# A change to a kernel

A Trainium2 kernel in raw Bass. Each change is traced through the code before it is run; then its result is given, and at the end why.

## The inputs

From the reference program:

~~~python
kernel_name = 'mk_hybrid_d1_jaxref_r8_65fd55'
~~~

The reference program's inputs, by name, type and shape:

~~~text
L0_attn_a_x: float32 [4, 1024, 128]
L0_attn_a_conv_w: float32 [128, 1, 4]
L0_attn_a_conv_b: float32 [128]
L0_attn_a_qk_w: float32 [256, 128]
L0_attn_a_v_w: float32 [256, 128]
L0_attn_a_g_w: float32 [256, 128]
L0_attn_a_g_b: float32 [256]
L0_attn_a_o_w: float32 [128, 256]
L0_attn_a_ln_g: float32 [128]
L0_attn_a_ln_b: float32 [128]
L0_attn_a_freqs: float32 [16, 16]
L0_attn_a_gamma: float32 [16, 1, 1]
L0_attn_b_Wq: float32 [128, 128]
L0_attn_b_Wk: float32 [128, 128]
L0_attn_b_Wv: float32 [128, 128]
L0_attn_b_Wo: float32 [128, 128]
L0_ffn_wqkv: float32 [2, 128, 1536]
L0_ffn_q_scale: float32 [2, 64]
L0_ffn_k_scale: float32 [2, 64]
L0_ffn_wo: float32 [2, 512, 128]
L0_ffn_ln_g: float32 [2, 128]
L0_ffn_ln_b: float32 [2, 128]
L0_ffn_w1: float32 [2, 128, 682]
L0_ffn_b1: float32 [2, 682]
L0_ffn_w2: float32 [2, 341, 128]
L0_ffn_b2: float32 [2, 128]
~~~

## The kernel

This version passes the check below. Parts that the changes do not touch are left out, as marked.

~~~python
import math
from contextlib import ExitStack
import concourse.bass as bass
from concourse import mybir
P = 128
NB, T = 4, 1024
NT = T // P
PAD = 4
EPS = 1e-5
F32 = mybir.dt.float32
BF16 = mybir.dt.bfloat16
ALU = mybir.AluOpType
ACT = mybir.ActivationFunctionType
AX_X = mybir.AxisListType.X
DEPTH = 2
NH, DH = 8, 64
INNER = NH * DH
NPAIR = NH // 2
WIN = 64
WK = P + WIN
HID_DIM = P * 4 * 2 // 3
NHC = 3
# ... lines 23 to 28 left out
CT = 2
TABLES = 1 + 10 * CT + 1
BH, BD = 16, 8
BG = 4
NG = NB * BH // BG
PARTS = 3
KS9 = PARTS * PARTS * BD
VCOLS = 32
RING = 3
# ... lines 38 to 40 left out
class Count:
    def __init__(self, sem, per, credit=0):
        self.sem, self.per, self.credit = sem, per, credit
    def at(self, g, k):
        return g * self.per + (self.credit + k)
def allocators(nc, ctx, prefix):
    def sb(name, shape, dt=F32):
        return ctx.enter_context(nc.sbuf_tensor(prefix + name, shape, dt))
    def ps(name, shape, dt=F32):
        return ctx.enter_context(nc.psum_tensor(prefix + name, shape, dt))
    def sem(name):
        return nc.alloc_semaphore(prefix + name)
# ... lines 53 to 55 left out
        self.keep, self.chunks, self.banks = keep, chunks, banks
        self.dst, self.rs, self.sq = dst, rs, sq
        self.s_centred = sem("n_centred")
        self.s_squared = sem("n_squared")
        self.s_copied = sem("n_copied")
        self.s_var = sem("n_var")
        self.s_ln = sem("n_ln")
        self.s_rstd = sem("n_rstd")
        self.s_out = sem("n_out")
    def tensor(self, pe, source, ready=None):
        for c in range(self.chunks + 1):
            if c < self.chunks:
                if ready:
                    ready(pe, c)
                if c >= 2:
                    pe.wait_ge(self.s_copied, c - 1)
                pe.matmul(self.banks[c % 2][:, :], self.keep["centre"][:, :], source(c),
                          start=True, stop=True).then_inc(self.s_centred, 1)
            if c >= 1:
                v = c - 1
                pe.wait_ge(self.s_squared, v + 1)
                if v >= 2:
                    pe.wait_ge(self.s_ln, v - 1)
                pe.matmul(self.banks[2 + v % 2][:, :], self.keep["mean"][:, :], self.sq[:, v % 2, :],
                          start=True, stop=True).then_inc(self.s_var, 1)
    def scalar(self, act):
        for c in range(self.chunks + 1):
            if c < self.chunks:
                act.wait_ge(self.s_copied, c + 1)
                if c >= 2:
                    act.wait_ge(self.s_var, c - 1)
                act.activation(self.sq[:, c % 2, :], self.dst(c), ACT.Square).then_inc(self.s_squared, 1)
            if c >= 1:
                v = c - 1
                act.wait_ge(self.s_var, v + 1)
                act.activation(self.rs(v), self.banks[2 + v % 2][:, :], ACT.Ln,
                               bias=self.keep["eps"][:, :]).then_inc(self.s_ln, 1)
        for c in range(self.chunks):
            act.wait_ge(self.s_ln, self.chunks)
            act.activation(self.rs(c), self.rs(c), ACT.Exp, scale=-0.5).then_inc(self.s_rstd, 1)
    def vector(self, dve):
        for c in range(self.chunks):
            dve.wait_ge(self.s_centred, c + 1)
            dve.tensor_copy(self.dst(c), self.banks[c % 2][:, :]).then_inc(self.s_copied, 1)
        for c in range(self.chunks):
            dve.wait_ge(self.s_squared, self.chunks)
            dve.wait_ge(self.s_rstd, c + 1)
            dve.tensor_tensor(self.dst(c), self.dst(c), self.rs(c), ALU.mult).then_inc(self.s_out, 1)
def half_columns(buffer, pad=0):
    return lambda c: buffer[:, c // 2, pad + c % 2 * 512:pad + (c % 2 + 1) * 512]
def ffn_stage(nc, d, keep, stage):
    X, ident, identb = keep["X"], keep["ident"], keep["identb"]
    with nc.cleanup_on_exit(), ExitStack() as ctx:
        sb, ps, sem = allocators(nc, ctx, f"ffn{stage}_")
# ... lines 110 to 117 left out
        QS = sb("QS", [P, DEPTH, 2, DH])
        rope = sb("rope", [P, DEPTH, 2, NT, 2, DH])
# ... lines 120 to 125 left out
        T1 = sb("T1", [P, 2, NH, DH])
        T2 = sb("T2", [P, 2, NH, DH])
# ... lines 128 to 132 left out
        NM = sb("NM", [P, 2, 2, NPAIR])
# ... lines 134 to 136 left out
        PT = sb("PT", [P, 2, NPAIR, P])
# ... lines 138 to 143 left out
        s_set, s_qkv, s_qkv1, s_mlp_w, s_wo, s_w2, s_bias, s_folded, s_w1, s_rope, s_rope1, s_scaled, s_zero = (
            sem(n) for n in ("set", "qkv", "qkv1", "mlp_w", "wo", "w2", "bias", "folded", "w1", "rope", "rope1",
                             "rope_scaled", "zero"))
        n_centred, n_squared, n_var, n_ln, n_rstd, n_out = (
            sem(n) for n in ("n_centred", "n_squared", "n_var", "n_ln", "n_rstd", "n_out"))
# ... lines 149 to 152 left out
        turned, qt, kt, v_mm, v_read = (sem(n) for n in ("turned", "qt", "kt", "v_mm", "v_read"))
        scores, negmax, probs, rden, normed = (
# ... lines 155 to 158 left out
        gelu, hid, u, u_edge, sq2, lnvar, rstd, hn, ynext, x_added = (
# ... lines 160 to 168 left out
        def mlp_at(i, phase):
# ... lines 170 to 173 left out
            at, lag = ahead[phase]
            if phase == "w2" and g - lag == LAST - 1:
                at = 2
# ... lines 177 to 252 left out
        def _(pe):
# ... lines 254 to 269 left out
            def fold_bias():
                pe.wait_ge(s_mlp_w, 16 * 3)
                pe.wait_ge(n_ln, EARLY)
                for l in range(DEPTH):
                    for h in range(2):
                        for j in range(NHC):
                            at = (l * 2 + h) * NHC + j
# ... lines 277 to 313 left out
            def score(x):
# ... lines 315 to 321 left out
                for w in range(2):
                    for e in range(2):
                        rows = slice(e * DH, (e + 1) * DH)
# ... lines 325 to 327 left out
                for p in range(NPAIR):
                    for w in range(2):
                        b, low, high = keys(x, w)
                        for e in range(2):
                            rows = slice(e * DH, (e + 1) * DH)
# ... lines 333 to 465 left out
        def _(act):
# ... lines 467 to 484 left out
            def exps(x, e):
# ... lines 486 to 490 left out
                for p in range(NPAIR):
                    last = act.activation(PB[:, x % 2, e, p, :], s_ps[:, e, p * P:(p + 1) * P], ACT.Exp,
                                          bias=NM[:, x % 2, e, p:p + 1],
# ... lines 494 to 501 left out
            for i in STEPS:
                g = mlp_at(i, "gate2")
                if g is not None:
# ... lines 505 to 508 left out
                    for n, j in enumerate((1, 0, 2)):
                        act.wait_ge(gate_mm, 3 * g + n + 1)
                        act.activation(G[:, j, :], mlp_bank(g, 1, j), ACT.Gelu,
                                       bias=B1[:, g // NT, 1, j:j + 1]).then_inc(gelu, 1)
# ... lines 513 to 740 left out
def attn_a_stage(nc, d, keep):
    X, ident = keep["X"], keep["ident"]
    with nc.cleanup_on_exit(), ExitStack() as ctx:
        sb, ps, sem = allocators(nc, ctx, "attn_a_")
        XIN = sb("XIN", [P, NB, T])
        XN = sb("XN", [P, NB, PAD + T])
        Wq, Wv, Wg = sb("Wq", [P, CT, P]), sb("Wv", [P, CT, P]), sb("Wg", [P, CT, P])
# ... lines 748 to 771 left out
        s_gamma, s_pos, s_ident, s_shared, s_w = (sem(n) for n in ("gamma", "pos", "ident", "shared", "w"))
        s_x = [sem(f"x{b}") for b in range(NB)]
        s_set, s_gp, s_tab, s_turns, s_trig, s_sin = (sem(n) for n in ("set", "gp", "tab", "turns", "trig", "sin"))
# ... lines 775 to 777 left out
        xt, xe, n_centred, n_squared, n_var, n_ln, n_rstd, n_out = (
# ... lines 779 to 783 left out
        kcos, v_mm, av, avg, summed, out_ready = (sem(n) for n in ("kcos", "v_mm", "av", "avg", "summed", "out_ready"))
        o_mm, e_squared, e_var, e_ln, e_rstd, e_gained, e_added = (
            sem(n) for n in ("o_mm", "e_squared", "e_var", "e_ln", "e_rstd", "e_gained", "e_added"))
        NCH = NB * T // 512
# ... lines 788 to 942 left out
        def _(act):
# ... lines 944 to 972 left out
            def square(n):
                for h in range(2):
                    act.wait_ge(qk_mm, 2 * n + h + 1)
                    if n >= 2:
                        act.wait_ge(ss_mm, 2 * (n - 2) + h + 1)
                    act.activation(SQ[:, n % 2, h, :], qk_ps[:, h, :], ACT.Square).then_inc(squared, 1)
# ... lines 979 to 1058 left out
        def _(dve):
# ... lines 1060 to 1071 left out
            at = 1
# ... lines 1073 to 1100 left out
            def decays(c):
# ... lines 1102 to 1104 left out
                dve.scalar_tensor_tensor(out=rdecay[:, c, :], in0=residue, scalar=2.0, in1=rdecay[:, c, :],
                                         op0=ALU.subtract, op1=ALU.mult).then_inc(s_newton, 1)
                dve.wait_ge(s_newton, c + 1)
                dve.scalar_tensor_tensor(out=decay[:, c, :], in0=rdecay[:, c, :], scalar=-1.0, in1=decay[:, c, :],
                                         op0=ALU.mult, op1=ALU.mult).then_inc(s_dr, 1)
                dve.wait_ge(s_dr, c + 1)
                dve.scalar_tensor_tensor(out=rdecay[:, c, 1:T], in0=rdecay[:, c, 1:T], scalar=-1.0,
                                         in1=decay1[:, c, 0:T - 1], op0=ALU.mult, op1=ALU.mult).then_inc(s_ratio, 1)
            def norm_out(k):
                dve.wait_ge(n_rstd, k + 1)
                dve.tensor_tensor(XN[:, k // 2, PAD + k % 2 * 512:PAD + (k % 2 + 1) * 512], qk_ps[:, k % 2, :],
                                  nrs[:, k % 2, :], ALU.mult).then_inc(n_out, 1)
            def convolve(b):
                tap = lambda j: XN[:, b, PAD - 3 + j:PAD - 3 + j + T]
                dve.wait_ge(s_tap, b + 1)
                for j in range(3):
                    if j:
                        dve.wait_ge(conv, 3 * b + j)
                    dve.scalar_tensor_tensor(out=XC[:, b, :], in0=tap(j), scalar=cw[:, j:j + 1], in1=XC[:, b, :],
                                             op0=ALU.mult, op1=ALU.add).then_inc(conv, 1)
            def e_output(j):
# ... lines 1126 to 1128 left out
                dve.scalar_tensor_tensor(out=gained[:, :], in0=e_bank(j, 0), scalar=lg[:, 0:1], in1=ers[:, j % 2, :],
                                         op0=ALU.mult, op1=ALU.mult).then_inc(e_gained, 1)
                dve.wait_ge(e_gained, j + 1)
                x = X[:, half(j)]
                dve.scalar_tensor_tensor(out=x, in0=gained[:, :], scalar=lb[:, 0:1], in1=x,
                                         op0=ALU.add, op1=ALU.add).then_inc(e_added, 1)
            angles(0)
            for b in range(NB):
                norm_out(2 * b)
                norm_out(2 * b + 1)
                if b == 0:
                    angles(1)
                    dve.wait_ge(s_w, 16 * N_W)
# ... lines 1142 to 1144 left out
            for w in WINDOWS:
                if w < NU:
# ... lines 1147 to 1156 left out
                    dve.tensor_tensor(A[:, :], cos[:, c, :], Q[:, PAD - 1:PAD - 1 + T], ALU.add).then_inc(kcos, 1)
                if w < NU:
                    dve.wait_ge(kcos, n + 1)
                    dve.wait_ge(v_mm, n + 1)
                    a = A[:, :].rearrange("p (h t) -> p h t", h=2)
                    dve.tensor_tensor(a, v_ps[:, :, :], a, ALU.mult).then_inc(av, 1)
# ... lines 1163 to 1166 left out
                    dve.tensor_tensor(A[:, :], A[:, :], G[:, n % 4, :], ALU.mult).then_inc(avg, 1)
                for j in e_norm_at(w):
                    e_output(j)
                if w < NU:
                    dve.wait_ge(avg, n + 1)
                    dve.wait_ge(s_ratio, c + 1)
                    dve.tensor_tensor_scan(M[:, :], rdecay[:, c, :], A[:, :], 0.0, ALU.mult, ALU.add).then_inc(summed, 1)
# ... lines 1174 to 1176 left out
                    dve.tensor_tensor(OUT[:, b % 2, c, :], M[:, :], Q[:, PAD:PAD + T], ALU.mult).then_inc(out_ready, 1)
# ... lines 1178 to 1180 left out
def wait(eng, sem, value):
    if not isinstance(value, int) or value > 0:
        eng.wait_ge(sem, value)
def attn_b_stage(nc, d, keep):
    X = keep["X"]
# ... lines 1186 to 1198 stand in the diff
        QS = sb("QS", [KS9 + PARTS, RING, BG, T], BF16)
        KS = sb("KS", [KS9 + PARTS, RING, BG, T], BF16)
        NX = sb("NX", [P, 2, 2, BG, NT])
        NM = sb("NM", [P, 2, BG * NT])
        NP = sb("NP", [P, 2, PARTS, BG * NT], BF16)
        NR = sb("NR", [P, 2, BG * NT])
        zeros = sb("zeros", [P, BG * NT])
        MT = sb("MT", [PARTS * BG * NT, 2, P], BF16)
        PT = sb("PT", [P, 2, BG, T])
        OS = sb("OS", [P, 2, T])
        OA, DA = rope[:, 0:2, :], rope[:, 2:4, :]
        s1_ps = [ps(f"s1_{i}", [P, 512]) for i in range(2)]
# ... lines 1211 to 1225 stand in the diff
        s1_mm, s1_read, maxima, parts = sem("s1_mm"), sem("s1_read"), sem("maxima"), sem("parts")
# ... lines 1227 to 1233 stand in the diff
        def max_group(n, slot):
            m = n + 1 if slot < MAX_SPLIT else n + 2
            return m if 0 <= m < NG else None
        def max_units(slot):
            i = MAX_TILES[slot]
            return [(i, c, g, pack) for c in range(i // 4 + 1) for g, pack in max_heads(i, c)]
# ... lines 1240 to 1264 left out
        def last_max(m):
            i, c, g, pack = max_units(MAX_SPLIT - 1)[-1]
# ... lines 1267 to 1314 stand in the diff
                    sp.dma_start(OA[to, b % 2, cols], OS[32 * g:32 * g + BD, n % 2, cols])\
                      .then_inc(s_back[half][n % 2], 16)
                    sp.dma_start(DA[to, b % 2, cols], OS[32 * g + BD:32 * g + 2 * BD, n % 2, cols])\
                      .then_inc(s_back[half][n % 2], 16)
            def rows(m):
# ... lines 1320 to 1359 stand in the diff
                width = hi - lo
                bank = s1_ps[k % 2]
                wait(pe, s1_read, k - 1)
                diagonal = hi == (i + 1) * P
                if diagonal:
                    at = bank[:, 0:pack * width].rearrange("p (q w) -> p q w", q=pack)[:, :, width - P:width]
# ... lines 1366 to 1372 left out
            def turn_unit(m):
# ... lines 1374 to 1376 left out
                pe.matmul(s1_ps[k % 2][0:PARTS * BG * NT, 0:P], NP[:, m % 2, :, :].rearrange("p a i -> p (a i)"),
                          keep["identb"][:, :], start=True, stop=True).then_inc(s1_mm, 1)
            def exp_unit(n, j, g, pack):
                k = s2_at[n, j, g]
                width = T - j * P
# ... lines 1382 to 1387 stand in the diff
                for q in range(0, pack, each):
                    at = bank[:, q * pitch:q * pitch + each * min(pitch, 512)]\
                        .rearrange("p (q w) -> p q w", q=each)[:, :, 0:P]
                    pe.matmul(at, keep["identb"][:, :], causal[:, 1:2, :].broadcast_to([P, each, P]), start=True,
                              stop=True)
                for q in range(pack):
                    for lo in range(0, width, 512):
                        hi = min(width, lo + 512)
                        last = pe.matmul(bank[:, q * pitch + lo:q * pitch + hi],
                                         KS[:, n % RING, g + q, j * P:(j + 1) * P],
                                         QS[:, n % RING, g + q, j * P + lo:j * P + hi], start=lo > 0, stop=True,
# ... lines 1399 to 1404 stand in the diff
                pe.wait_ge(probs, last_exp(n, j) + 1)
                lo, hi = max(j * P, half * 512), (half + 1) * 512
                for g in range(BG):
                    last = pe.matmul(o_ps[half][VCOLS * g:VCOLS * (g + 1), lo - half * 512:512], VQ[:, n % 2, g, j, :],
                                     PT[:, j % 2, g, lo - j * P:hi - j * P], start=(j == 0),
                                     stop=(j == 4 * half + 3), skip_group_check=True)
                last.then_inc(pv, 1)
            def output_unit(b, half):
                k = s1_at["out", b, half]
                wait(pe, s1_read, k - 1)
# ... lines 1415 to 1421 stand in the diff
                    if m is not None and slot == MAX_SPLIT:
                        pe.wait_ge(s_load[m % RING], 16 * LOADS * (m // RING + 1))
                    heads = exp_heads(slot) if 0 <= n < NG else []
                    v, j = (n, slot - 1) if slot else (n - 1, NT - 1)
                    halves = list(range(j // 4, 2)) if 0 <= v < NG else []
                    pieces, done = len(heads) + len(halves), 0
                    def some_maxima(done):
                        for unit in scores[len(scores) * done // pieces:len(scores) * (done + 1) // pieces]:
                            max_unit(m, *unit)
                        return done + 1
                    for k, (g, pack) in enumerate(heads):
                        exp_unit(n, slot, g, pack)
                        done = some_maxima(done)
                        if slot == TURN_SLOT and k == 0 and n + 1 < NG:
                            turn_unit(n + 1)
                        if len(halves) == 2 and k == len(heads) // 2 - 1:
                            value_block(v, j, halves[0])
                            done = some_maxima(done)
                        if halves and k == len(heads) - 1:
                            value_block(v, j, halves[-1])
                            done = some_maxima(done)
                    if not heads:
                        for unit in scores[:1]:
                            max_unit(m, *unit)
                        if slot == TURN_SLOT and n == -1:
# ... lines 1447 to 1471 stand in the diff
                    act.wait_ge(s_back[half][n % 2], 32 * BG * (n // 2))
                act.activation(OS[:, n % 2, half * 512:(half + 1) * 512], o_ps[half][:, :], ACT.Copy)\
                   .then_inc(o_read[half], 1)
            def exp_unit(n, j, g, pack):
# ... lines 1476 to 1482 left out
                act.activation(PT[:, j % 2, g:g + pack, 0:width],
                               s2_ps[k % 2][:, 0:pack * pitch].rearrange("p (q w) -> p q w", q=pack)[:, :, 0:width],
                               ACT.Exp).then_inc(probs, 1)
            for n in range(NG):
                for j in range(NT):
                    for g, pack in exp_heads(j):
# ... lines 1489 to 1533 stand in the diff
                dve.wait_ge(s1_mm, k + 1)
                dve.tensor_reduce(NX[:, m % 2, c, g:g + pack, i],
                                  s1_ps[k % 2][:, 0:pack * (hi - lo)].rearrange("p (q w) -> p q w", q=pack),
# ... lines 1537 to 1544 left out
            def turn_unit(m):
# ... lines 1546 to 1549 left out
                dve.tensor_copy(MT[:, m % 2, :], s1_ps[k % 2][0:PARTS * BG * NT, 0:P]).then_inc(s1_read, 1)
            def denominators(b, lo, hi):
                half = lo // 512
                for i in range(2):
                    dve.wait_ge(s_back[half][i], 32 * BG * (2 * b + 2))
                dve.reciprocal(DA[:, b % 2, lo:hi], DA[:, b % 2, lo:hi]).then_inc(s_rden, 1)
            def scale(b, half):
# ... lines 1557 to 1560 left out
            def output_unit(b, half):
# ... lines 1562 to 1564 left out
                dve.tensor_tensor(x, s1_ps[k % 2][:, :], x, ALU.add).then_inc(s1_read, 1)
# ... lines 1566 to 1596 left out
        @block.gpsimd
        def _(pool):
            pool.memset(zeros[:, :], 0.0).then_inc(s_set, 1)
# ... lines 1600 to 1613 stand in the diff
                    .then_inc(vq, 1)
            def offsets(m):
                i = m % 2
# ... lines 1617 to 1621 left out
                pool.tensor_tensor(part(0), nm, zeros[:, :], ALU.add).then_inc(parts, 1)
                pool.wait_ge(parts, 4 * m + 1)
                pool.tensor_tensor(nr, nm, part(0), ALU.subtract).then_inc(parts, 1)
                pool.wait_ge(parts, 4 * m + 2)
                pool.tensor_tensor(part(1), nr, zeros[:, :], ALU.add).then_inc(parts, 1)
# ... lines 1627 to 1636 stand in the diff
        sb, ps, sem = allocators(nc, ctx, "out_")
        O = sb("O", [P, NB * NT, P])
        bank = [ps(f"bank{i}", [P, 512]) for i in range(4)]
        s_turned, s_copied, s_stored = sem("turned"), sem("copied"), sem("stored")
# ... lines 1641 to 1643 left out
        def _(pe):
            for n in range(N):
                if n >= 4:
                    pe.wait_ge(s_copied, n - 3)
                for i in range(4):
                    at = (4 * n + i) * P
# ... lines 1650 to 1665 left out
def network(nc, d, out):
    part = lambda name: {k[len(name) + 1:]: v for k, v in d.items() if k.startswith(name + "_")}
    shared = part("shared")
    with ExitStack() as ctx:
        sb = lambda name, shape, dt=F32: ctx.enter_context(nc.sbuf_tensor(name, shape, dt))
        keep = {"X": sb("X", [P, NB * T]), "ident": sb("ident", [P, P]), "identb": sb("identb", [P, P], BF16),
                "mean": sb("mean", [P, P]), "centre": sb("centre", [P, P]), "eps": sb("eps", [P, 1])}
# ... lines 1673 to 1690 left out
def xpos_tables(np):
    half = np.arange(0, DH, 2, dtype=np.float32)
# ... lines 1693 to 1696 left out
    scale = base[None, :] ** ((t - T // 2) / (WIN // 2)).astype(np.float64)[:, None]
# ... lines 1698 to 1702 left out
def rope_tables(np):
    dim = np.arange(0, BD, 2, dtype=np.float32)
    inv_freq = np.float32(1.0) / np.float32(10000.0) ** (dim / np.float32(BD))
    angle = (np.arange(T, dtype=np.float32)[None, :] * inv_freq[:, None]).astype(np.float64)
    angle = np.tile(np.repeat(angle, 2, 0), (BH, 1))
    sign = np.where(np.arange(P) % 2, 1.0, -1.0)[:, None]
    cos, sin = np.cos(angle), np.sin(angle) * sign
    s = 1.0 / np.sqrt(np.float64(BD))
    return np.stack([cos * s, sin * s, cos, sin], 1).astype(np.float32)
def kernel(**inputs):
    import ml_dtypes
    import numpy as np
    import concourse.bacc as bacc
    from concourse.bass_utils import run_bass_kernel_spmd
    a = {name[len("L0_"):]: np.ascontiguousarray(value) for name, value in inputs.items()}
# ... lines 1718 to 1723 stand in the diff
        "shared_identb": np.eye(P, dtype=np.float32).astype(bf16),
        "shared_mean": np.full((P, P), 1.0 / P, np.float32),
        "shared_centre": (np.eye(P) - 1.0 / P).astype(np.float32),
# ... lines 1727 to 1740 left out
        "attn_a_ln_g": column(a["attn_a_ln_g"]),
        "attn_a_ln_b": column(a["attn_a_ln_b"]),
# ... lines 1743 to 1754 stand in the diff
    chunked = lambda v: np.concatenate([v, np.zeros(v.shape[:-1] + (NHC * HC - HID_DIM,), v.dtype)], -1)\
        .reshape(v.shape[:-1] + (NHC, HC))
# ... lines 1757 to 1774 left out
~~~

## The check

Each version is built for the chip and then run in the instruction-level simulator with its race detector on. The run must end, and the outputs must be finite and agree with the reference within bounds. A version can fail by a data race, a semaphore race, a deadlock, NaN or inf, wrong values, a read of memory that it has not written, or a refusal by the build. The simulator fills memory that was never written with NaN and refuses most reads of bytes that still belong to an earlier tile.

## Change 1, to the kernel above

~~~diff
--- before.py
+++ after.py
@@ -1186,13 +1186,12 @@
     with nc.cleanup_on_exit(), ExitStack() as ctx:
         sb, ps, sem = allocators(nc, ctx, "attn_b_")
         XN = sb("XN", [P, NB, T])
-        XB = sb("XB", [P, T])
+        XE = sb("XE", [P, T])
         W = sb("W", [P, 4, P])
         Wv, Wo = sb("Wv", [P, P]), sb("Wo", [P, P])
         rope = sb("rope", [P, 4, T])
         causal = sb("causal", [P, 2, P], BF16)
-        T1, T2 = sb("T1", [P, T]), sb("T2", [P, T])
-        R = sb("R", [P, T])
+        TA, TB = sb("TA", [P, 2, T]), sb("TB", [P, 2, T])
         RP = sb("RP", [P, 2, PARTS, T], BF16)
         VB = sb("VB", [P, NG, NT, BG, BD])
         VQ = sb("VQ", [P, 2, BG, NT, VCOLS])
@@ -1211,15 +1210,17 @@
         o_ps = [ps(f"o_{i}", [P, 512]) for i in range(2)]
         s2_ps = [ps(f"s2_{i}", [P, 1024]) for i in range(2)]
         qk_dram = nc.dram_tensor("attn_b_qk_parts", (2, PARTS, NB * P, T), BF16, kind="Internal").ap()
-        norm = Norm(sem, keep, NB * T // 512, [o_ps[0], o_ps[1], s1_ps[0], s1_ps[1]], dst=half_columns(XN),
-                    rs=half_columns(PT[:, 0]), sq=T1[:, :].rearrange("p (a t) -> p a t", a=2))
-        s_w, s_set, vq_set = sem("w"), sem("set"), sem("vq_set")
-        count = lambda name, per: Count(sem(name), per)
-        xb, ab_mm, v_mm = count("xb", 1), count("ab_mm", 4), count("v_mm", 1)
-        turned, rsum, p1, r1, p2, p3 = (count("rotated", 4), count("rsum", 2), count("p1", 2), count("r1", 2),
-                                        count("p2", 2), count("p3", 2))
+        n_sq = PT[:, 0, 0, :].rearrange("p (a t) -> p a t", a=2)
+        n_rs = PT[:, 0, 1, :].rearrange("p (a t) -> p a t", a=2)
+        xn_half = half_columns(XN)
+        NCH = NB * T // 512
+        s_wq, s_wk, s_w, s_set, vq_set = sem("wq"), sem("wk"), sem("w"), sem("set"), sem("vq_set")
+        n_centred, n_squared, n_var, n_ln, n_rstd, n_out = (sem("n_centred"), sem("n_squared"), sem("n_var"), sem("n_ln"),
+                                                            sem("n_rstd"), sem("n_out"))
+        ab_mm, v_mm, v_copied = sem("ab_mm"), sem("v_mm"), sem("v_copied")
+        turned, held, rotated = sem("turned"), sem("held"), sem("rotated")
+        rsum, p1, r1, p2, p3 = sem("rsum"), sem("p1"), sem("r1"), sem("p2"), sem("p3")
         s_parts_out = [sem("q_out"), sem("k_out")]
-        v_copied = count("v_copied", 1)
         s_load = [sem(f"load{i}") for i in range(RING)]
         s_rows = [sem(f"rows{i}") for i in range(2)]
         s_back = [[sem(f"back{half}_{i}") for i in range(2)] for half in range(2)]
@@ -1227,7 +1228,8 @@
         s2_mm, probs, pv, vq = sem("s2_mm"), sem("probs"), sem("pv"), sem("vq")
         o_read = [sem("o_read0"), sem("o_read1")]
         s_rden, s_scaled, s_added = sem("rden"), sem("scaled"), sem("added")
-        SETS, LOADS, WLOADS = 3, 6 * BG, 8 + RING
+        SETS, LOADS, WLOADS = 3, 2 * PARTS, 3 + RING
+        PIECES = 9
         def max_heads(i, c):
             pack = BG if (i, c) in ((0, 0), (4, 1)) else 2 if (i, c) in ((1, 0), (5, 1)) else 1
             return [(g, pack) for g in range(0, BG, pack)]
@@ -1267,48 +1269,52 @@
             return s1_at[m, i, c, g]
         def last_exp(n, j):
             return s2_at[n, j, exp_heads(j)[-1][0]]
-        def over_sequences(eng, work):
-            work(0)
-            with eng.Fori(1, NB) as b:
-                work(b)
+        def work_buffers(b, w):
+            if b == 2:
+                return ((XN[:, 0, :], XN[:, 1, :]), (XE[:, :], XN[:, 2, :]))[w]
+            return TA[:, w, :], TB[:, w, :]
+        def first_units():
+            return sum(len(max_units(slot)) for slot in range(NT))
         def chunk_keys(i, c):
             return c * 512, min((c + 1) * 512, (i + 1) * P)
         block = ctx.enter_context(nc.Block())
         @block.sync
         def _(sp):
-            for i, n in enumerate(("WqT", "WqpT", "WkT", "WkpT")):
-                sp.dma_start(W[:, i, :], d[n]).then_inc(s_w, 16)
+            for w, (s, names) in enumerate(((s_wq, ("WqT", "WqpT")), (s_wk, ("WkT", "WkpT")))):
+                for i in range(2):
+                    sp.dma_start(W[:, 2 * w + i, :], d[names[i]]).then_inc(s, 16)
+                    sp.dma_start(rope[:, 2 * w + i, :], d["rope"][:, 2 * w + i, :]).then_inc(s, 16)
             sp.dma_start(Wv[:, :], d["WvT"]).then_inc(s_w, 16)
-            sp.dma_start(rope[:, :, :], d["rope"]).then_inc(s_w, 16)
             sp.dma_start(causal[:, :, :], d["causal"]).then_inc(s_w, 16)
             sp.dma_start(Wo[:, :], d["WoT"]).then_inc(s_w, 16)
             for k in range(RING):
                 sp.dma_start(KS[KS9:KS9 + PARTS, k, :, :], d["ones"].unsqueeze(1).broadcast_to([PARTS, BG, T]))\
                   .then_inc(s_w, 16)
-            def store_parts(b):
-                for w in range(2):
-                    sp.wait_ge(p3.sem, p3.at(b, w + 1))
-                    sp.dma_start(qk_dram[w][:, bass.ds(b * P, P), :].rearrange("a c t -> c a t"), RP[:, w, :, :])\
-                      .then_inc(s_parts_out[w], 16)
-            over_sequences(sp, store_parts)
-            for w in range(2):
-                sp.wait_ge(s_parts_out[w], 16 * NB)
+            def store_parts(b, w):
+                sp.wait_ge(p3, 2 * b + w + 1)
+                sp.dma_start(qk_dram[w][:, b * P:(b + 1) * P, :].rearrange("a c t -> c a t"), RP[:, w, :, :])\
+                  .then_inc(s_parts_out[w], 16)
             def load(m):
-                for g in range(BG):
-                    rows = slice((m * BG + g) * BD, (m * BG + g + 1) * BD)
-                    for a in range(PARTS):
-                        at = slice(a * PARTS * BD, (a + 1) * PARTS * BD)
-                        q = qk_dram[0][a, rows, :].unsqueeze(0).broadcast_to([PARTS, BD, T])
-                        k = qk_dram[1][:, rows, :]
-                        sp.dma_start(QS[at, m % RING, g, :], q).then_inc(s_load[m % RING], 16)
-                        sp.dma_start(KS[at, m % RING, g, :], k).then_inc(s_load[m % RING], 16)
+                rows = slice(m * BG * BD, (m + 1) * BG * BD)
+                sp.wait_ge(s_parts_out[0], 16 * (m // 4 + 1))
+                for a in range(PARTS):
+                    at = slice(a * PARTS * BD, (a + 1) * PARTS * BD)
+                    q = qk_dram[0][a, rows, :].rearrange("(e g) t -> e (g t)", g=BG).unsqueeze(0)\
+                        .broadcast_to([PARTS, BD, BG * T])
+                    sp.dma_start(QS[at, m % RING, :, :].rearrange("p g t -> p (g t)"), q).then_inc(s_load[m % RING], 16)
+                sp.wait_ge(s_parts_out[1], 16 * (m // 4 + 1))
+                for a in range(PARTS):
+                    at = slice(a * PARTS * BD, (a + 1) * PARTS * BD)
+                    k = qk_dram[1][:, rows, :].rearrange("c (e g) t -> c e (g t)", g=BG)
+                    sp.dma_start(KS[at, m % RING, :, :].rearrange("p g t -> p (g t)"), k).then_inc(s_load[m % RING], 16)
             def store_out(n, half):
                 b = n // 4
                 sp.wait_ge(o_read[half], n + 1)
                 if b >= 2:
                     sp.wait_ge(s1_mm, s1_at["out", b - 2, half] + 1)
                 else:
-                    sp.wait_ge(turned.sem, 4 * NB)
+                    sp.wait_ge(turned, 8)
+                    sp.wait_ge(rotated, 4 * (NB - 1))
                 cols = slice(half * 512, (half + 1) * 512)
                 for g in range(BG):
                     to = slice(n % 4 * 32 + g * BD, n % 4 * 32 + (g + 1) * BD)
@@ -1320,40 +1326,96 @@
                 sp.wait_ge(s1_read, s1_at["turn", m] + 1)
                 sp.dma_start(QS[KS9:KS9 + PARTS, m % RING, :, :].rearrange("a g t -> a (g t)"), MT[:, m % 2, :])\
                   .then_inc(s_rows[m % 2], 16)
+            for w in range(2):
+                store_parts(0, w)
             for m in range(RING):
                 load(m)
+            for w in range(2):
+                store_parts(1, w)
             rows(0)
+            for w in range(2):
+                store_parts(2, w)
             for n in range(NG):
                 if n >= 1:
                     store_out(n - 1, 1)
                 if n + 1 < NG:
                     rows(n + 1)
                 store_out(n, 0)
+                if n == 2:
+                    for w in range(2):
+                        store_parts(3, w)
                 if n + RING < NG:
                     sp.wait_ge(s2_mm, last_exp(n, NT - 1) + 1)
                     load(n + RING)
             store_out(NG - 1, 1)
         @block.tensor
         def _(pe):
-            norm.tensor(pe, lambda c: X[:, c * 512:(c + 1) * 512])
-            pe.wait_ge(s_w, 16 * WLOADS)
-            pe.wait_ge(norm.s_out, norm.chunks)
-            def project(b):
-                pe.wait_ge(xb.sem, xb.at(b, 1))
-                for w in range(4):
-                    wait(pe, turned.sem, turned.at(b, w - 1))
+            def centre(c):
+                if c >= 2:
+                    pe.wait_ge(n_out, c - 1)
+                pe.matmul(s1_ps[c % 2][:, :], keep["centre"][:, :], X[:, c * 512:(c + 1) * 512], start=True, stop=True)\
+                  .then_inc(n_centred, 1)
+            def mean(c):
+                pe.wait_ge(n_squared, c + 1)
+                if c >= 2:
+                    pe.wait_ge(n_ln, c - 1)
+                if c >= 4:
+                    pe.wait_ge(v_copied, 2 * (c // 2 - 1))
+                pe.matmul(o_ps[c % 2][:, :], keep["mean"][:, :], n_sq[:, c % 2, :], start=True, stop=True)\
+                  .then_inc(n_var, 1)
+            def product(b, w, i, h):
+                if (i, h) == (0, 0):
+                    pe.wait_ge((s_wq, s_wk)[w], 16 * 4)
+                pe.wait_ge(n_out, 2 * b + h + 1)
+                if (b, w) == (0, 1):
+                    pe.wait_ge(turned, 2 * i + h + 1)
+                elif (b, w) == (1, 0):
+                    pe.wait_ge(turned, 4 + 2 * i + h + 1)
+                elif b:
+                    pe.wait_ge(held, 4 * (b - 1) + 2 * (w - 1) + i + 1)
+                pe.matmul(s2_ps[i][:, h * 512:(h + 1) * 512], W[:, 2 * w + i, :], XN[:, b, h * 512:(h + 1) * 512],
+                          start=True, stop=True).then_inc(ab_mm, 1)
+            def value_product(b):
+                pe.wait_ge(s_w, 16 * WLOADS)
+                pe.wait_ge(n_ln, min(2 * b + 4, NCH))
+                wait(pe, v_copied, 2 * b)
+                for t in range(NT):
+                    last = pe.matmul(o_ps[t // 4][:, t % 4 * P:(t % 4 + 1) * P], XN[:, b, t * P:(t + 1) * P], Wv[:, :],
+                                     start=True, stop=True)
+                last.then_inc(v_mm, 1)
+            def projections(b, w):
+                for i in range(2):
                     for h in range(2):
-                        last = pe.matmul(s2_ps[w % 2][:, h * 512:(h + 1) * 512], W[:, w, :],
-                                         XB[:, h * 512:(h + 1) * 512], start=True, stop=True)
-                    last.then_inc(ab_mm.sem, 1)
-                wait(pe, v_copied.sem, v_copied.at(b, 0))
-                for t in range(NT):
-                    last = pe.matmul(s1_ps[t // 4][:, t % 4 * P:(t % 4 + 1) * P], XB[:, t * P:(t + 1) * P], Wv[:, :],
-                                     start=True, stop=True)
-                last.then_inc(v_mm.sem, 1)
-            over_sequences(pe, project)
-            pe.wait_ge(v_copied.sem, NB)
-            pe.wait_ge(turned.sem, 4 * NB)
+                        product(b, w, i, h)
+            def projection_piece(k):
+                b, k = 2 + k // PIECES, k % PIECES
+                if k < 8:
+                    product(b, k // 4, k // 2 % 2, k % 2)
+                else:
+                    value_product(b)
+            for c in range(2):
+                centre(c)
+            for c in range(2):
+                mean(c)
+            projections(0, 0)
+            for c in range(2, 4):
+                centre(c)
+            projections(0, 1)
+            for c in range(2, 4):
+                mean(c)
+            value_product(0)
+            for c in range(4, 6):
+                centre(c)
+            projections(1, 0)
+            for c in range(4, 6):
+                mean(c)
+            projections(1, 1)
+            for c in range(6, 8):
+                centre(c)
+            value_product(1)
+            for c in range(6, 8):
+                mean(c)
+            pe.wait_ge(n_out, NCH)
             def max_unit(m, i, c, g, pack):
                 k = s1_at[m, i, c, g]
                 lo, hi = chunk_keys(i, c)
@@ -1382,6 +1444,8 @@
                 pitch = T // pack if j < 7 else P
                 bank = s2_ps[k % 2]
                 wait(pe, probs, k - 1)
+                if (n, j, g) == (0, 0, 0):
+                    pe.wait_ge(held, 4 * (NB - 1))
                 if (j, g) == (0, 0):
                     pe.wait_ge(s_rows[n % 2], 16 * (n // 2 + 1))
                 each = max(1, 512 // pitch)
@@ -1399,6 +1463,8 @@
                                          skip_group_check=True)
                 last.then_inc(s2_mm, 1)
             def value_block(n, j, half):
+                if (n, j) == (0, 0):
+                    pe.wait_ge(v_copied, 2 * NB)
                 if j == 0:
                     wait(pe, o_read[half], n)
                     pe.wait_ge(vq, n + 1)
@@ -1415,7 +1481,8 @@
                 pe.wait_ge(s_scaled, 2 * b + half + 1)
                 pe.matmul(s1_ps[k % 2][:, :], Wo[:, :], OA[:, b % 2, half * 512:(half + 1) * 512],
                           start=True, stop=True).then_inc(s1_mm, 1)
-            def step(n):
+            FIRST = first_units() - NT
+            def step(n, first):
                 for slot in range(NT):
                     m = max_group(n, slot)
                     scores = [] if m is None else max_units(slot)
@@ -1447,25 +1514,94 @@
                             turn_unit(0)
                         for unit in scores[1:]:
                             max_unit(m, *unit)
+                            if m == 0:
+                                before, first = first, first + 1
+                                for k in range(2 * PIECES * before // FIRST, 2 * PIECES * first // FIRST):
+                                    projection_piece(k)
                         for half in halves:
                             value_block(v, j, half)
                 for b in range(NB):
                     if n == final_step(b):
                         for half in range(2):
                             output_unit(b, half)
+                return first
+            first = 0
             for n in range(-2, NG + 1):
-                step(n)
+                first = step(n, first)
         @block.scalar
         def _(act):
-            norm.scalar(act)
-            def split(b):
-                for w in range(2):
-                    act.wait_ge(rsum.sem, rsum.at(b, w + 1))
-                    wait(act, s_parts_out[w], 16 * b)
-                    act.activation(RP[:, w, 0, :], R[:, :], ACT.Copy).then_inc(p1.sem, 1)
-                    act.wait_ge(r1.sem, r1.at(b, w + 1))
-                    act.activation(RP[:, w, 1, :], R[:, :], ACT.Copy).then_inc(p2.sem, 1)
-            over_sequences(act, split)
+            act.preload_act_table_set("natural_log_exp_and_others")
+            def square(c):
+                act.wait_ge(n_centred, c + 1)
+                if c >= 2:
+                    act.wait_ge(n_var, c - 1)
+                act.activation(n_sq[:, c % 2, :], s1_ps[c % 2][:, :], ACT.Square).then_inc(n_squared, 1)
+            def rstd(c):
+                act.wait_ge(n_var, c + 1)
+                if c >= 2:
+                    act.wait_ge(n_out, c - 1)
+                act.activation(n_rs[:, c % 2, :], o_ps[c % 2][:, :], ACT.Ln, bias=keep["eps"][:, :]).then_inc(n_ln, 1)
+                act.wait_ge(n_ln, c + 1)
+                act.activation(n_rs[:, c % 2, :], n_rs[:, c % 2, :], ACT.Exp, scale=-0.5).then_inc(n_rstd, 1)
+            def first_part(b, w):
+                act.wait_ge(rsum, 2 * b + w + 1)
+                wait(act, s_parts_out[w], 16 * b)
+                act.activation(RP[:, w, 0, :], work_buffers(b, w)[0], ACT.Copy).then_inc(p1, 1)
+            def second_part(b, w):
+                act.wait_ge(r1, 2 * b + w + 1)
+                act.activation(RP[:, w, 1, :], work_buffers(b, w)[0], ACT.Copy).then_inc(p2, 1)
+            def hold(b, w):
+                if b == 2:
+                    act.wait_ge(v_mm, 2 + w)
+                else:
+                    act.wait_ge(p3, (0 if b == 1 else 2) + w + 1)
+                for i in range(2):
+                    act.wait_ge(ab_mm, 8 * b + 4 * w + 2 * i + 2)
+                    act.activation(work_buffers(b, w)[i], s2_ps[i][:, :], ACT.Copy).then_inc(held, 1)
+            def copy_values(b):
+                act.wait_ge(v_mm, b + 1)
+                for half in range(2):
+                    act.activation(VB[:, 4 * b:4 * b + 4, 4 * half:4 * half + 4, :, :]
+                                   .rearrange("p g t h e -> p t g (h e)"),
+                                   o_ps[half][:, :].rearrange("p (t g x) -> p t g x", t=4, g=BH // BG), ACT.Copy)\
+                       .then_inc(v_copied, 1)
+            for c in range(2):
+                square(c)
+            for c in range(2):
+                rstd(c)
+            first_part(0, 0)
+            for c in range(2, 4):
+                square(c)
+            for c in range(2, 4):
+                rstd(c)
+            first_part(0, 1)
+            for w in range(2):
+                second_part(0, w)
+            copy_values(0)
+            for c in range(4, 6):
+                square(c)
+            for c in range(4, 6):
+                rstd(c)
+            hold(1, 0)
+            hold(1, 1)
+            for c in range(6, 8):
+                square(c)
+            copy_values(1)
+            for c in range(6, 8):
+                rstd(c)
+            hold(2, 0)
+            for w in range(2):
+                first_part(1, w)
+            copy_values(2)
+            hold(2, 1)
+            for w in range(2):
+                second_part(1, w)
+            for w in range(2):
+                hold(3, w)
+            copy_values(3)
+            for w in range(2):
+                first_part(2, w)
+            act.wait_ge(n_out, NCH)
             def copy_out(n, half):
                 act.wait_ge(pv, pv_at[n, 4 * half + 3, half] + 1)
                 if n >= 2:
@@ -1489,45 +1625,53 @@
                         exp_unit(n, j, g, pack)
                         if (j, g) == (1, 0) and n >= 1:
                             copy_out(n - 1, 1)
+                        if (n, j, g) == (0, 1, 1):
+                            for w in range(2):
+                                second_part(2, w)
+                        if (n, j, g) == (1, 1, 1):
+                            for w in range(2):
+                                first_part(3, w)
+                        if (n, j, g) == (1, 7, 0):
+                            for w in range(2):
+                                second_part(3, w)
                         if (j, g) == (5, 0):
                             copy_out(n, 0)
             copy_out(NG - 1, 1)
         @block.vector
         def _(dve):
             dve.memset(NX[:, :, 1, :, 0:4], 3e38).then_inc(s_set, 1)
-            norm.vector(dve)
-            dve.wait_ge(s_w, 16 * WLOADS)
+            def normed(c):
+                dve.wait_ge(n_rstd, c + 1)
+                dve.tensor_tensor(xn_half(c), s1_ps[c % 2][:, :], n_rs[:, c % 2, :], ALU.mult).then_inc(n_out, 1)
+            def turn_and_add(w):
+                dve.wait_ge((s_wq, s_wk)[w], 16 * 4)
+                for i, dst in enumerate((TA, TB)):
+                    for h in range(2):
+                        half = slice(h * 512, (h + 1) * 512)
+                        dve.wait_ge(ab_mm, 4 * w + 2 * i + h + 1)
+                        dve.tensor_tensor(dst[:, w, half], s2_ps[i][:, half], rope[:, 2 * w + i, half], ALU.mult)\
+                           .then_inc(turned, 1)
+                dve.wait_ge(turned, 4 * w + 4)
+                dve.tensor_tensor(TA[:, w, :], TA[:, w, :], TB[:, w, :], ALU.add).then_inc(rsum, 1)
+            def remainder(w):
+                dve.wait_ge(p1, w + 1)
+                dve.wait_ge(rsum, w + 1)
+                dve.tensor_tensor(TA[:, w, :], TA[:, w, :], RP[:, w, 0, :], ALU.subtract).then_inc(r1, 1)
+            def third_part(w):
+                dve.wait_ge(p2, w + 1)
+                dve.wait_ge(r1, w + 1)
+                dve.tensor_tensor(RP[:, w, 2, :], TA[:, w, :], RP[:, w, 1, :], ALU.subtract).then_inc(p3, 1)
+            for c in range(2):
+                normed(c)
+            for w in range(2):
+                turn_and_add(w)
+            for w in range(2):
+                remainder(w)
+            for w in range(2):
+                third_part(w)
+            for c in range(2, NCH):
+                normed(c)
             dve.wait_ge(s_set, SETS)
-            def rotate(b):
-                for w in range(2):
-                    if w == 0:
-                        wait(dve, p3.sem, p3.at(b, 0))
-                    for i, dst in enumerate((T1, T2)):
-                        dve.wait_ge(ab_mm.sem, ab_mm.at(b, 2 * w + i + 1))
-                        wait(dve, rsum.sem, rsum.at(b, w))
-                        for h in range(2):
-                            half = slice(h * 512, (h + 1) * 512)
-                            last = dve.tensor_tensor(dst[:, half], s2_ps[i][:, half], rope[:, 2 * w + i, half], ALU.mult)
-                        last.then_inc(turned.sem, 1)
-                    dve.wait_ge(turned.sem, turned.at(b, 2 * w + 2))
-                    wait(dve, p3.sem, p3.at(b, w))
-                    dve.tensor_tensor(R[:, :], T1[:, :], T2[:, :], ALU.add).then_inc(rsum.sem, 1)
-                    dve.wait_ge(p1.sem, p1.at(b, w + 1))
-                    dve.wait_ge(rsum.sem, rsum.at(b, w + 1))
-                    dve.tensor_tensor(R[:, :], R[:, :], RP[:, w, 0, :], ALU.subtract).then_inc(r1.sem, 1)
-                    dve.wait_ge(p2.sem, p2.at(b, w + 1))
-                    dve.wait_ge(r1.sem, r1.at(b, w + 1))
-                    dve.tensor_tensor(RP[:, w, 2, :], R[:, :], RP[:, w, 1, :], ALU.subtract).then_inc(p3.sem, 1)
-                dve.wait_ge(v_mm.sem, v_mm.at(b, 1))
-                for g in range(BH // BG):
-                    for half in range(2):
-                        v = s1_ps[half][:, :].rearrange("p (t g h e) -> p t g h e", t=4, g=BH // BG, h=BG)[:, :, g]
-                        last = dve.tensor_copy(
-                            VB[:, bass.ds(b * (BH // BG) + g, 1), 4 * half:4 * half + 4, :, :]
-                            .rearrange("p a t h e -> p (a t) h e"), v)
-                last.then_inc(v_copied.sem, 1)
-            over_sequences(dve, rotate)
-            dve.wait_ge(v_copied.sem, NB)
             def max_unit(m, i, c, g, pack):
                 k = s1_at[m, i, c, g]
                 lo, hi = chunk_keys(i, c)
@@ -1600,14 +1744,32 @@
             pool.memset(VQ[:, :, :, :, :], 0.0).then_inc(vq_set, 1)
             pool.wait_ge(vq_set, 1)
             pool.memset(VQ[:, :, :, :, BD:2 * BD], 1.0).then_inc(s_set, 1)
-            pool.wait_ge(norm.s_out, norm.chunks)
-            def fetch(b):
-                wait(pool, v_mm.sem, v_mm.at(b, 0))
-                pool.tensor_copy(XB[:, :], XN[:, bass.ds(b, 1), :].rearrange("p a t -> p (a t)")).then_inc(xb.sem, 1)
-            over_sequences(pool, fetch)
             pool.wait_ge(s_set, SETS)
-            pool.wait_ge(v_copied.sem, NB)
+            def turn_and_add(b, w):
+                pool.wait_ge((s_wq, s_wk)[w], 16 * 4)
+                k = 4 * (b - 1) + 2 * w
+                for i, at in enumerate(work_buffers(b, w)):
+                    pool.wait_ge(held, k + i + 1)
+                    pool.tensor_tensor(at, at, rope[:, 2 * w + i, :], ALU.mult).then_inc(rotated, 1)
+                a, c = work_buffers(b, w)
+                pool.wait_ge(rotated, k + 2)
+                pool.tensor_tensor(a, a, c, ALU.add).then_inc(rsum, 1)
+            def remainder(b, w):
+                at = work_buffers(b, w)[0]
+                pool.wait_ge(p1, 2 * b + w + 1)
+                pool.wait_ge(rsum, 2 * b + w + 1)
+                pool.tensor_tensor(at, at, RP[:, w, 0, :], ALU.subtract).then_inc(r1, 1)
+            def third_part(b, w):
+                pool.wait_ge(p2, 2 * b + w + 1)
+                pool.wait_ge(r1, 2 * b + w + 1)
+                pool.tensor_tensor(RP[:, w, 2, :], work_buffers(b, w)[0], RP[:, w, 1, :], ALU.subtract).then_inc(p3, 1)
+            def parts_of(b):
+                for w in range(2):
+                    remainder(b, w)
+                for w in range(2):
+                    third_part(b, w)
             def values(m):
+                pool.wait_ge(v_copied, 2 * (m // 4 + 1))
                 if m >= 2:
                     pool.wait_ge(pv, pv_at[m - 2, NT - 1, 1] + 1)
                 pool.tensor_copy(VQ[:, m % 2, :, :, 0:BD].rearrange("p h t e -> p t h e"), VB[:, m, :, :, :])\
@@ -1627,10 +1789,22 @@
                 pool.wait_ge(parts, 4 * m + 3)
                 pool.tensor_tensor(part(2), nr, part(1), ALU.subtract).then_inc(parts, 1)
             values(0)
+            for w in range(2):
+                turn_and_add(1, w)
+            parts_of(1)
+            for w in range(2):
+                turn_and_add(2, w)
             for m in range(NG):
                 offsets(m)
                 if m + 1 < NG:
                     values(m + 1)
+                if m == 0:
+                    parts_of(2)
+                if m == 1:
+                    for w in range(2):
+                        turn_and_add(3, w)
+                if m == 2:
+                    parts_of(3)
 def output_stage(nc, out, keep):
     X, ident = keep["X"], keep["ident"]
     with nc.cleanup_on_exit(), ExitStack() as ctx:
@@ -1718,6 +1892,7 @@
     tiles = lambda v: v.reshape(CT, P).T
     column = lambda v: v.reshape(P, 1)
     pairs = np.arange(P) ^ 1
+    by_row = np.arange(P).reshape(NG // NB, BG, BD).transpose(0, 2, 1).reshape(P)
     bf16 = ml_dtypes.bfloat16
     arrays = {
         "shared_ident": np.eye(P, dtype=np.float32),
@@ -1743,12 +1918,12 @@
         "ffn_band": band_masks(np).astype(bf16),
         "ffn_rope": xpos_tables(np),
         "attn_b_causal": causal_masks(np).astype(bf16),
-        "attn_b_rope": rope_tables(np),
+        "attn_b_rope": rope_tables(np)[by_row],
         "attn_b_ones": np.ones((PARTS, T), np.float32).astype(bf16),
-        "attn_b_WqT": a["attn_b_Wq"].T,
-        "attn_b_WqpT": a["attn_b_Wq"][pairs].T,
-        "attn_b_WkT": a["attn_b_Wk"].T,
-        "attn_b_WkpT": a["attn_b_Wk"][pairs].T,
+        "attn_b_WqT": a["attn_b_Wq"][by_row].T,
+        "attn_b_WqpT": a["attn_b_Wq"][pairs][by_row].T,
+        "attn_b_WkT": a["attn_b_Wk"][by_row].T,
+        "attn_b_WkpT": a["attn_b_Wk"][pairs][by_row].T,
         "attn_b_WvT": a["attn_b_Wv"].T,
         "attn_b_WoT": a["attn_b_Wo"].T,
     }
~~~

### Trace

1. Hunks in order.
 - Buffers: `XB`, `T1`, `T2`, `R` go; `XE`, `TA`, `TB` come.
 - The `Norm` helper goes; `n_sq` and `n_rs` live in `PT[:, 0]`. Plain semaphores replace `Count`; `LOADS` is 6 and `WLOADS` is 6.
 - `over_sequences` goes; `work_buffers` and `first_units` come.
 - SP: weights split over `s_wq`, `s_wk`, `s_w`; `store_parts(b, w)` interleaved with `load`, `rows`, `store_out`.
 - PE: norm and projections of b = 0, 1 up front; b = 2, 3 as pieces among the m = 0 maxima. Waits on `held` and `v_copied` are added to the attention units.
 - ACT: square, rstd, parts, `hold`, `copy_values`; `second_part(2)`, `first_part(3)`, `second_part(3)` sit inside the exp loop.
 - DVE: normed, rotation of b = 0. Pool: rotation and parts of b = 1, 2, 3, some of it inside the `for m` loop.
 - Host: rows permuted with `by_row`.

2. Space. Growth is `TA`+`TB` (16384 B) against `T1`+`T2`+`R` (12288 B), 4096 B. The printed buffers of the stage are XN 16384, XE 4096, W 2048, Wv/Wo 1024, rope 16384, causal 512, TA/TB 16384, RP 12288, VB 16384, VQ 8192, QS 24576, KS 24576, NX..MT 2048, PT 32768, OS 8192, giving 185856. `keep` adds 18180, total 204036. The Trainium skill's SBUF page gives about 208 KiB usable, 212992, so it fits.

3. Norm banks. `centre(2)` overwrites `s1_ps[0]` after `n_out >= 1`, which follows `normed(0)`, itself behind `n_rstd`, `n_var` and `n_squared`. `mean(4)` takes `o_ps[0]` after `n_ln >= 3` and `v_copied >= 2`, so both the Ln of chunk 2 and `copy_values(0)` are past. `value_product(0)` waits `n_ln >= 4`. `mean(6)` waits `v_copied >= 4`. These close.

4. Projections into `s2_ps[i]`. (0,1) waits `turned` 1..4; (1,0) waits 5..8; (1,1) waits `held >= i + 1`; (2,0) waits `held >= 2 + i + 1`; (3,1) waits `held >= 8 + i + 1`. `held` gains 2 per `hold`, and each value names the previous read of that bank. `hold` waits `ab_mm >= 8b + 4w + 2i + 2`, for b=3, w=1, i=1 this is 32, the last.

5. Buffers in `hold`. Is `XN[:, 0]` still read when `hold(2, 0)` writes it? It waits `v_mm >= 2`, after `value_product(1)`; matmuls complete in program order, so all b = 0, 1 reads are done. `hold(2, 1)` waits `v_mm >= 3`, which releases `XN[:, 2]`. `hold(1, w)` waits `p3 >= w + 1`, `hold(3, w)` waits `p3 >= w + 3`: TA and TB slot w are free.

6. Shared counters. `rsum`, `r1` and `p3` are raised by DVE (to 2) and then by Pool. Can Pool's first `rsum` arrive early? It waits `held`, which waits `p3 >= 1`; DVE reaches `third_part(0)` only after both sums and both remainders, and `third_part(1)` precedes `hold(1, 1)`. Pool's `r1` waits `p1 >= 3`, after ACT passed `second_part(0, 1)`. No mixed wait appears.

7. ACT insertion (0, 1, 1): `second_part(2, w)` waits `r1 >= 5`. Pool's `parts_of(2)` follows `offsets(0)` and `values(1)`; `values(1)` has no `pv` wait, as m < 2. `first_part(2, w)` already ran before the exps. This advances.

8. ACT insertion (1, 1, 1): `first_part(3, 0)` waits `rsum >= 7`. Pool reaches `turn_and_add(3, 0)` after `values(2)`, which waits for `pv_at[0, 7, 1]`. PE issues that block in step 1, slot 0, after the (1, 0, g) units. ACT reaches (1, 1, 1) later than (1, 0, 3), so it has served these. `store_out(0, 0)` on SP waits `rotated >= 12`, met by the same Pool code. This advances.

9. ACT insertion (1, 7, 0): `second_part(3, 0)` does `act.wait_ge(r1, 2 * b + w + 1)`, so `r1 >= 7`. Increments are DVE 2, Pool b=1 to 4, b=2 to 6; the seventh is `remainder(3, 0)` inside `parts_of(3)`. Where does Pool issue it? In the `for m` body at m = 2, after `offsets(2)` and after `values(3)`. `values(3)` has
 `pool.wait_ge(pv, pv_at[m - 2, NT - 1, 1] + 1)`,
 that is value block (1, 7, 1).

10. Where does PE issue block (1, 7, 1)? `v, j = (n, slot - 1) if slot else (n - 1, NT - 1)`, so in step 2, slot 0. `halves = list(range(7 // 4, 2))` is `[1]`. It is issued at `if halves and k == len(heads) - 1`, after every exp unit of (2, 0). How many heads has slot 0? `exp_heads` is not printed, but `width` is 1024 at j = 0, and `pitch = T // pack` must hold it in a `[P, 1024]` bank, so pack is 1 and there are four: (2,0,0) to (2,0,3).

11. Can PE issue those four? Each does `wait(pe, probs, k - 1)`, which asks that ACT has finished the unit two before. (2,0,2) needs ACT's exp of (2,0,0), and (2,0,3) needs that of (2,0,1). ACT's stream is fixed: after (1,7,0) it must pass `second_part(3, 0)` before any n = 2 exp. Pool's stream is fixed too: `values(3)` before `parts_of(3)`.

12. The cycle is: ACT waits `r1 >= 7` from Pool; Pool waits `pv` of (1, 7, 1) from PE; PE waits `probs` of (2, 0, 0) from ACT. No other engine raises `r1` after DVE's two, and the `pv` count is raised only by `value_block`. DVE and SP cannot break it. The condition `(n, j, g) == (1, 7, 0)` is surely met, since head g = 0 exists for every j.

13. Remaining places. `LOADS = 2 * PARTS` matches three q and three k DMAs. `s_wq` and `s_wk` each get four DMAs, as `16 * 4` asks; `s_w` gets 3 + RING. `store_out` for b < 2 waits `turned` 8 and `rotated` 12 before it overwrites `rope`. The `"(e g) t"` reading agrees with `by_row`, which reorders (g, e) to (e, g). GpSimd touches only SBUF in the new code; ACT copies PSUM out. Nothing faulty is met before the cycle.

14. The cycle of step 12 does not depend on timing: three in-order streams and three counters hold it on every schedule. No race or wrong operand was found ahead of it. The forecast is a deadlock around the start of group 2.

Verdict before the run: it deadlocks (chance of passing: 4 in 100).

### Result

The version deadlocked.

~~~text
DeadlockException: Deadlock detected!
simulate(): machine quiescent with 55 timeline(s) still parked — deadlock:
  core 0 I-11261: parked on SemWait { wait: SyncWait { sync_type: semaphore, id: 142, ant_name: Some("attn_b_o_read1"), wait_mode: sem_ge_imm, wait_value: Some(2), wait_reg: None }, receive_overhead_ns: 0 }
  core 0 I-12582: parked on SemWait { wait: SyncWait { sync_type: semaphore, id: 138, ant_name: Some("attn_b_probs"), wait_mode: sem_ge_imm, wait_value: Some(45), wait_reg: None }, receive_overhead_ns: 29 }
  core 0 I-16531: parked on SemWait { wait: SyncWait { sync_type: semaphore, id: 119, ant_name: Some("attn_b_r1"), wa
~~~

## Trying a fix

Step 12 named this cycle: PE parked on `probs` 45 before (2,0,2) and ACT likely the waiter on `r1`, whose value is cut. `o_read1` 2 is SP in `store_out(1, 1)`, downstream. `second_part(3, w)` must follow the n = 2, j = 0 exps; (2, 1, 1) does.

~~~diff
--- before.py
+++ after.py
@@ -1632,5 +1632,5 @@
                             for w in range(2):
                                 first_part(3, w)
-                        if (n, j, g) == (1, 7, 0):
+                        if (n, j, g) == (2, 1, 1):
                             for w in range(2):
                                 second_part(3, w)
~~~

At (2,1,1) ACT has served all four (2,0,g) units, so PE can issue block (1,7,1), Pool passes `values(3)` and `remainder(3, w)` raises `r1` to 8. The new risk is `turn_unit(3)`: its `offsets(3)` now waits behind `parts_of(3)`. Step 0 has the same shape with `second_part(2, w)` at (0,1,1) before `turn_unit(1)`, and the run got past it. No count changes. A hidden later race remains possible. Chance of passing: 88 in 100.

The patched version passed the check.

The patch cures the fault and keeps the interleaving; it was not run on a chip. "must follow the n = 2, j = 0 exps" is too strong: by `wait(pe, probs, k - 1)`, (2, 0, 3) needs only those through (2, 0, 1), so a place after that would also do. "now waits behind `parts_of(3)`" is false, as Pool's order was already so. Unit (2, 0, 2) rests on the left-out `exp_heads`.

## Why change 1 failed

The rule comes from the code: an engine's stream is in order, so a wait placed before an instruction must not need a count that another engine raises only after that instruction. Before the change ACT and DVE made the parts of every b in `over_sequences`, before their attention loops, and Pool only copied `XN` to `XB` there, so no wait on `r1` stood among the exps. A chip would be expected to hang too (not run): the Trainium skill's page on hangs names unsatisfiable semaphore waits as a cause.

The trace in hindsight. The forecast was right. Steps 9 to 12 decided it: step 9 found `r1 >= 7` behind `values(3)`, step 10 placed block (1, 7, 1) after the exp units of (2, 0), and step 12 closed the cycle. Step 10 rested on `exp_heads`, which is left out, and inferred four heads at j = 0 from `width` and `pitch`; the run is consistent with that, though it does not prove it. The patched version keeps the insertions of steps 7 and 8 unchanged, so their findings that `second_part(2, w)` and `first_part(3, w)` advance are borne out in the simulator.

To carry over. When work with a cross-engine wait is slotted into an in-order loop, follow the awaited increment back through each engine's own earlier waits, and check that none needs something the waiting engine issues only after the insertion point.
